# A change to a kernel

A Trainium2 kernel in raw Bass. Each change is traced through the code before it is run; then its result is given, and at the end why.

## The inputs

From the reference program:

~~~python
kernel_name = 'mk_flamingo_gated_d1_seqx_r2_a7fab2'
~~~

The reference program's inputs, by name, type and shape:

~~~text
x: float32 [2, 2048, 512]
ctx_1024: float32 [2, 128, 512]
g_xattn: float32 [1]
g_ffn: float32 [1]
L0_xattn_w_q: float32 [512, 512]
L0_xattn_b_q: float32 [512]
L0_xattn_w_k: float32 [512, 512]
L0_xattn_b_k: float32 [512]
L0_xattn_w_v: float32 [512, 512]
L0_xattn_b_v: float32 [512]
L0_xattn_w_o: float32 [512, 512]
L0_xattn_b_o: float32 [512]
L0_ffn_router_w: float32 [16, 512]
L0_ffn_router_b: float32 [16]
L0_ffn_w1: float32 [16, 512, 2048]
L0_ffn_b1: float32 [16, 2048]
L0_ffn_w2: float32 [16, 2048, 512]
L0_ffn_b2: float32 [16, 512]
~~~

## The kernel

This version passes the check below. Parts that the changes do not touch are left out, as marked.

~~~python
import concourse.bass as bass
from concourse import mybir
from contextlib import ExitStack
F32 = mybir.dt.float32
F32R = mybir.dt.float32r
I32 = mybir.dt.int32
U32 = mybir.dt.uint32
ALU = mybir.AluOpType
ACT = mybir.ActivationFunctionType
AX = mybir.AxisListType
P = 128
D = 512
DC = D // P
H = 16
DH = D // H
HQ = P // DH
KEYS = 128
BATCH = 2
SEQ = 2048
TOK = BATCH * SEQ
GT = 512
TPG = GT // P
G = TOK // GT
GPB = SEQ // GT
NHALF = 2 * TPG
HH = H // 2
SCALE = DH ** -0.5
EPS = 1e-5
E = 16
F = 2048
FU = F // P
CAP = -(-5 * TOK * 2 // (4 * E))
ST = CAP // P
UPL = 2
PAIRS = FU // UPL
NRAW = 4
TABLE = (E + 1) * CAP
assert CAP % P == 0
SLOTS = [
# ... lines 40 to 48 left out
PREP_USES = 6
ITERATIONS = G + 2
LOOP = (2, G - 1)
def uses_of(g):
    def there(u):
        return not isinstance(g, int) or 0 <= g - u[2] < G
    return [u for slot in SLOTS for u in slot if there(u)]
ALL_USES = sum(len(slot) for slot in SLOTS)
LOOP_BASE = PREP_USES + sum(len(uses_of(g)) for g in range(-1, LOOP[0]))
class Work:
    def __init__(self, g):
        self.order = [u[:2] for u in uses_of(g)]
        if isinstance(g, int):
            self.base = PREP_USES + sum(len(uses_of(i)) for i in range(-1, g))
            self.parity = self.base % 2
        else:
            self.base = (g - LOOP[0]) * ALL_USES + LOOP_BASE
            self.parity = LOOP_BASE % 2
        self.g = g
    def has(self, lag):
        return not isinstance(self.g, int) or 0 <= self.g - lag < G
    def bank(self, *use):
        return (self.parity + self.order.index(use)) % 2
    def count(self, *use):
        return self.base + self.order.index(use) + 1
    def count_before(self, *use):
        if isinstance(self.g, int):
            return Work(self.g - 1).count(*use)
        return self.count(*use) - ALL_USES
    def slot(self, j):
        return [u for u in SLOTS[j] if self.has(u[2])]
class Steps:
    def __init__(self, eng, sem):
        self.eng, self.sem, self.base, self.n = eng, sem, 0, 0
    def link(self, ins):
        self.n += 1
        ins.then_inc(self.sem, 1)
        self.eng.wait_ge(self.sem, self.base + self.n)
    def enter(self, base):
        self.base, self.n = base, 0
LINKS_PREP = 2
LINKS_NORM = 14
LINKS_CHOOSE = 4
LINKS_PLACE = 26
def links_of(g):
    def has(lag):
        return not isinstance(g, int) or 0 <= g - lag < G
    return (has(0) * NHALF + has(-1) * LINKS_NORM + has(1) * 2 * LINKS_NORM
            + has(2) * (LINKS_CHOOSE + LINKS_PLACE))
def build(nc, x, ctxT, gx, gf, wqT, bq, wkT, bk, wvT, bv, woT, bo, rwT, rb, w1, b1, w2, b2, out):
    xn_dram = nc.dram_tensor("xn_rows", [TOK + CAP, D], F32, kind="Internal").ap()
    table = nc.dram_tensor("slot_table", [TABLE + 2 * TOK, 2], I32, kind="Internal").ap()
    ctx = ExitStack()
    with ctx:
        def sem(name):
            return ctx.enter_context(nc.semaphore(name))
        psum = ctx.enter_context(nc.psum_tensor("banks", [P, 8, 512], F32))
        def wbank(b):
            return psum[:, 4 + b, :]
        ident = ctx.enter_context(nc.sbuf_tensor("ident", [P, P], F32))
        tgx = ctx.enter_context(nc.sbuf_tensor("tanh_gx", [P, 1], F32))
        tgf = ctx.enter_context(nc.sbuf_tensor("tanh_gf", [P, 1], F32))
        b1_sb = ctx.enter_context(nc.sbuf_tensor("b1_cols", [P, E * FU], F32))
        with ExitStack() as one:
            def sb(name, shape, dt=F32):
                return one.enter_context(nc.sbuf_tensor(name, shape, dt))
# ... lines 115 to 118 left out
            iota_e = sb("iota_e", [P, E])
# ... lines 120 to 122 left out
            tok_f = sb("tok_f", [P, TPG])
            trash_f = sb("trash_f", [P, 2, TPG])
# ... lines 125 to 135 left out
            v_all = sb("v_all", [P, BATCH * D])
            v_cur = sb("v_cur", [P, D])
            x_sb = sb("x_sb", [P, TPG, D])
            xr = sb("xr", [P, TPG, D])
# ... lines 140 to 148 left out
            x2 = sb("x2", [P, 2, D])
            xn2 = sb("xn2", [P, 2, D])
            x2T = sb("x2T", [P, DC, GT])
            stats = sb("stats", [P, TPG, 6])
# ... lines 153 to 157 left out
            nmax = sb("nmax", [P, 2, HH])
# ... lines 159 to 161 left out
            logits = sb("logits", [P, TPG, E])
            top = sb("top", [P, TPG, 8])
            topi = sb("topi", [P, TPG, 8], U32)
            topf = sb("topf", [P, 2, TPG])
            onehot = sb("onehot", [P, 2, TPG, E])
            chosen = sb("chosen", [P, TPG, E])
            run = sb("running_base", [P, TPG + 1, E])
            counts = sb("counts", [P, 2, TPG, E])
            pos = sb("pos", [P, TPG, E])
            prod = sb("prod", [P, 2, TPG, E])
            pk = sb("pk", [P, 2, TPG])
            kept = sb("kept", [P, 2, TPG])
            part = sb("part", [P, 2, TPG])
            dest_f = sb("dest_f", [P, 2, TPG])
            dest = sb("dest", [P, 2, TPG], I32)
            entry = sb("entry", [P, 2, TPG, 2], I32)
            vdiff = sb("vdiff", [P, TPG])
            gexp = sb("gexp", [P, TPG])
            gk = sb("gk", [P, 2, TPG])
            den = sb("den", [P, TPG])
# ... lines 182 to 184 left out
        with ExitStack() as two:
            def sb(name, shape, dt=F32):
                return two.enter_context(nc.sbuf_tensor(name, shape, dt))
# ... lines 188 to 214 left out
        x_loaded = sem("x_loaded")
        xr_loaded = sem("xr_loaded")
        xr_ready = sem("xr_ready")
        dve_step = sem("dve_step")
        xn_ready = sem("xn_ready")
        work_filled = sem("work_filled")
        work_drained = sem("work_drained")
# ... lines 222 to 231 left out
        v_ready = sem("v_ready")
        xn2_ready = sem("xn2_ready")
        x2_stored = [sem(f"x2_stored{i}") for i in range(2)]
        xn2_stored = [sem(f"xn2_stored{i}") for i in range(2)]
        chosen_ready = sem("chosen_ready")
        vdiff_ready = sem("vdiff_ready")
        gexp_done = sem("gexp_done")
        entry_ready = sem("entry_ready")
        scattered = sem("scattered")
        entry_free = sem("entry_free")
# ... lines 242 to 262 left out
        passed = sem("passed")
        b1_taken = sem("b1_taken")
        def wait_apart(eng, s, value):
            eng.wait_ge(s, value)
            eng.sem_inc(passed, 1)
        def first_wait(eng, s, value):
            if not isinstance(value, int) or value > 0:
                eng.wait_ge(s, value)
        def rows_of(t, g):
            return t[bass.ds(g * GT, GT), :].rearrange("(t p) n -> p t n", p=P)
        block = ctx.enter_context(nc.Block())
        @block.sync
        def _(sp):
# ... lines 276 to 290 left out
            for i in range(ST):
                rows = slice(TOK + i * P, TOK + (i + 1) * P)
                sp.dma_start(xn_dram[rows, :], x2[:, 0, :]).then_inc(init_stored, 16)
                sp.dma_start(out[rows, :], x2[:, 0, :]).then_inc(init_stored, 16)
            def loads_and_stores(g):
                w = Work(g)
                if w.has(-1):
                    sp.wait_ge(xn_ready, TPG * g + TPG)
                    sp.dma_start(x_sb[:], rows_of(x, g + 1)).then_inc(x_loaded, 16)
                if w.has(1):
                    for t in range(TPG):
                        rows = bass.ds((g - 1) * GT + t * P, P)
                        sp.wait_ge(work_drained, w.count("O", t))
                        sp.dma_start(out[rows, :], x2[:, t % 2, :]).then_inc(x2_stored[t % 2], 16)
                        if t % 2:
                            for u in (t - 1, t):
                                rows = bass.ds((g - 1) * GT + u * P, P)
                                sp.wait_ge(xn2_ready, (g - 1) * TPG + u + 1)
                                sp.dma_start(xn_dram[rows, :], xn2[:, u % 2, :])\
                                    .then_inc(xn2_stored[u % 2], 16)
                    for i in range(2):
                        sp.wait_ge(x2_stored[i], g * (16 * TPG // 2))
                        sp.wait_ge(xn2_stored[i], g * (16 * TPG // 2))
                    if w.has(0):
                        sp.dma_start(xr[:], rows_of(x, g)).then_inc(xr_loaded, 16)
            for g in range(LOOP[0]):
                loads_and_stores(g)
# ... lines 318 to 362 left out
            def add_bo(g):
                pool.wait_ge(xr_loaded, 16 * g + 16)
                pool.tensor_tensor(xr[:], xr[:], bo_sb[:, None, :].broadcast_to([P, TPG, D]), ALU.add)\
                    .then_inc(xr_ready, 1)
            def scatter(g, t):
                wait_apart(pool, entry_ready, g + 1)
                for k in range(2):
                    pool.indirect_dma_start(
                        out=table[:, :], out_offset=bass.IndirectOffsetOnAxis(ap=dest[:, k, t:t + 1], axis=0),
                        in_=entry[:, k, t, :], in_offset=None).then_inc(scattered, 16)
            def softmax_norm(g, j):
                pool.wait_ge(rinv_ready, NHALF * g + j + 1)
                pool.tensor_tensor(prob[:, j % 2], prob[:, j % 2],
                                   rinv[:, j % 2, :, None].broadcast_to([P, HH, KEYS]), ALU.mult)\
                    .then_inc(prob_ready, 1)
            def step(g):
                w = Work(g)
                for j in range(NHALF):
                    if j >= 1 and w.has(0):
                        softmax_norm(g, j - 1)
                    if j == 0 and w.has(1):
                        softmax_norm(g - 1, NHALF - 1)
                        add_bo(g - 1)
                    if j >= TPG and w.has(2):
                        scatter(g - 2, j - TPG)
                if w.has(2):
                    pool.wait_ge(scattered, (g - 1) * (16 * 2 * TPG))
                    pool.sem_inc(entry_free, 1)
# ... lines 391 to 403 left out
            def load_table(e):
                pool.dma_start(tab_next[:], table[bass.ds(e * CAP, CAP), :].rearrange("(p i) w -> p i w", i=ST))\
                    .then_inc(tab_loaded, 16)
            def gather(e):
                wait_apart(pool, tab_loaded, 16 * e + 16)
                for i in range(ST):
                    pool.indirect_dma_start(
                        out=xg[:, i, :], out_offset=None, in_=xn_dram[:, :],
                        in_offset=bass.IndirectOffsetOnAxis(ap=tab_next[:, i, 0:1], axis=0))\
                        .then_inc(gathered[i], 16)
# ... lines 414 to 444 left out
            def x_hi(w, t):
                act.wait_ge(work_filled, w.count("xT", t))
                act.activation(xnT_h[:, :, t * P:(t + 1) * P],
                               wbank(w.bank("xT", t)).rearrange("p (c n) -> p c n", c=DC), ACT.Copy)\
                    .then_inc(xT_hi, 1)
            def query_hi(w, c):
                act.wait_ge(work_filled, w.count("q", c))
                act.activation(qT_h[:, c, :], wbank(w.bank("q", c)), ACT.Identity,
                               bias=bq_sb[:, c:c + 1]).then_inc(q_hi, 1)
# ... lines 454 to 462 left out
            def take_pT(g, j):
                act.wait_ge(pT_filled, NHALF * g + j + 1)
                h0, t = (j // TPG) * HH, j % TPG
                act.activation(probT[:, h0:h0 + HH, t * P:(t + 1) * P],
                               psum[:, 6:8, :].rearrange("p a (h n) -> p (a h) n", h=HQ), ACT.Copy)\
                    .then_inc(pT_taken, 1)
            def step(g):
                w = Work(g)
                for j in range(NHALF):
                    for kind, i, _ in w.slot(j):
                        if kind == "xT":
                            x_hi(w, i)
                        elif kind == "q":
                            query_hi(w, i)
                        elif kind == "pv":
                            act.wait_ge(work_filled, w.count("pv", i))
                            act.activation(oT_h[:, i, :], wbank(w.bank("pv", i)), ACT.Copy).then_inc(o_hi, 1)
                        elif kind == "rt":
                            act.wait_ge(vdiff_ready, g - 1)
                            act.activation(gexp[:], vdiff[:], ACT.Exp).then_inc(gexp_done, 1)
                    if j < 2 and w.has(1):
                        take_pT(g - 1, NHALF - 2 + j)
                    if j >= 2 and w.has(0):
                        take_pT(g, j - 2)
                    if w.has(0):
                        exps(g, j)
# ... lines 489 to 511 left out
            def rows_hi(e, i):
                act.wait_ge(xg_turned, e * ST + i + 1)
                act.activation(xT_h[:, :, i * P:(i + 1) * P],
                               psum[:, 5 + i % 3, :].rearrange("p (c n) -> p c n", c=DC), ACT.Copy)\
                    .then_inc(xg_hi, 1)
# ... lines 517 to 549 left out
            def take(w, use):
                pe.wait_ge(work_drained, w.count(*use) - 2)
                return wbank(w.bank(*use))
# ... lines 553 to 567 left out
            def turn_x(w, g, t):
                pe.wait_ge(xn_ready, TPG * g + t + 1)
                dst = take(w, ("xT", t))
                for c in range(DC):
                    ins = pe.transpose(dst[:, c * P:(c + 1) * P], xn[:, t % 2, c * P:(c + 1) * P], ident[:])
                ins.then_inc(work_filled, 1)
# ... lines 574 to 619 left out
            def turn_x2(w, g, t):
                pe.wait_ge(xn2_ready, TPG * g + t + 1)
                dst = take(w, ("x2T", t))
                for c in range(DC):
                    ins = pe.transpose(dst[:, c * P:(c + 1) * P], xn2[:, t % 2, c * P:(c + 1) * P], ident[:])
                ins.then_inc(work_filled, 1)
# ... lines 626 to 633 left out
            def count_chosen(w, g):
                pe.wait_ge(chosen_ready, g + 1)
                dst = take(w, ("rt", 0))
                m = chosen[:].rearrange("p t e -> p (t e)")
                pe.matmul(dst[:, 0:TPG * E], before[:], m, start=True, stop=True)
                pe.matmul(dst[:, TPG * E:2 * TPG * E], ones[:], m, start=True, stop=True).then_inc(work_filled, 1)
            def step(g):
                w = Work(g)
                for j in range(NHALF):
                    for kind, i, lag in w.slot(j):
                        if kind == "O":
                            project(w, i)
                        elif kind == "x2T":
                            turn_x2(w, g - lag, i)
                        elif kind == "lg":
                            route_logits(w)
                        elif kind == "xT":
                            turn_x(w, g + 1, i)
                        elif kind == "q":
                            query(w, i)
                        elif kind == "pv":
                            context(w, g - lag, i)
                        elif kind == "rt":
                            count_chosen(w, g - 2)
                    if j < 2 and w.has(1):
                        turn_probs(g - 1, NHALF - 2 + j)
                    if j >= 2 and w.has(0):
                        turn_probs(g, j - 2)
                    if w.has(0):
                        scores(w, g, j)
# ... lines 664 to 728 left out
        def _(dve):
            steps = Steps(dve, dve_step)
            link = steps.link
            def f32(ap):
                return ap.bitcast(F32)
# ... lines 734 to 757 left out
            dve.wait_ge(w_hi, DC + 2)
            dve.tensor_tensor(wq_l[:], raw_w[0], f32(wq_h[:]), ALU.subtract).then_inc(kbd_ready, 1)
            dve.tensor_tensor(wo_l[:], raw_w[3], f32(wo_h[:]), ALU.subtract).then_inc(kbd_ready, 1)
            dve.wait_ge(tanh_done, 2)
            dve.tensor_scalar(bo_sb[:], bo_sb[:], tgx[:, 0:1], None, ALU.mult).then_inc(bo_ready, 1)
            assert steps.n == LINKS_PREP, steps.n
            steps.enter(LINKS_PREP)
            def norm_stats(src, t0, n, to):
                a, b = t0, t0 + n
                mv, rs = to
                for t in range(a, b):
                    ins = dve.bn_stats(stats[:, t, :], src(t))
                link(ins)
                dve.sem_inc(passed, 1)
                for t in range(a, b):
                    ins = dve.bn_aggr(mv[:, t, :], stats[:, t, :])
                link(ins)
                link(dve.tensor_scalar(ve[:, a:b], mv[:, a:b, 1], EPS, None, ALU.add))
                dve.tensor_scalar(nhv[:, a:b], ve[:, a:b], -0.5, None, ALU.mult)
                link(dve.tensor_scalar(nt[:, a:b].bitcast(I32), ve[:, a:b].bitcast(I32), 1, None,
                                       ALU.logical_shift_right))
                link(dve.tensor_scalar(rs[:, a:b].bitcast(I32), nt[:, a:b].bitcast(I32), -1.0, 1597463007.0,
                                       ALU.mult, ALU.add))
                for r in range(3):
                    link(dve.tensor_tensor(nt[:, a:b], rs[:, a:b], rs[:, a:b], ALU.mult))
                    link(dve.tensor_tensor(nt[:, a:b], nt[:, a:b], nhv[:, a:b], ALU.mult))
                    ins = dve.scalar_tensor_tensor(out=rs[:, a:b], in0=nt[:, a:b], scalar=1.5, in1=rs[:, a:b],
                                                   op0=ALU.add, op1=ALU.mult)
                    if r < 2:
                        link(ins)
                link(ins)
            def normalise(dst, src, t, to):
                mv, rs = to
                return dve.tensor_scalar(dst, src, mv[:, t, 0:1], rs[:, t:t + 1], ALU.subtract, ALU.mult)
            def x_stats(g):
                dve.wait_ge(x_loaded, 16 * g + 16)
                norm_stats(lambda t: x_sb[:, t, :], 0, TPG, x_mv)
            def x_norm(t):
                normalise(xn[:, t % 2, :], x_sb[:, t, :], t, x_mv).then_inc(xn_ready, 1)
            def x_lo(w, g, t):
                dve.wait_ge(xT_hi, TPG * g + t + 1)
                ts = slice(t * P, (t + 1) * P)
                dve.tensor_tensor(xnT_l[:, :, ts], wbank(w.bank("xT", t)).rearrange("p (c n) -> p c n", c=DC),
                                  f32(xnT_h[:, :, ts]), ALU.subtract).then_inc(work_drained, 1)
            def query_lo(w, g, c):
                dve.wait_ge(q_hi, DC * g + c + 1)
                dve.scalar_tensor_tensor(out=qT_l[:, c, :], in0=wbank(w.bank("q", c)),
                                         scalar=bq_sb[:, c:c + 1], in1=f32(qT_h[:, c, :]),
                                         op0=ALU.add, op1=ALU.subtract).then_inc(work_drained, 1)
            def context_lo(w, g, c):
                dve.wait_ge(o_hi, DC * g + c + 1)
                dve.tensor_tensor(oT_l[:, c, :], wbank(w.bank("pv", c)), f32(oT_h[:, c, :]),
                                  ALU.subtract).then_inc(work_drained, 1)
            def row_max(g, j):
                b = j % 2
                dve.wait_ge(s_filled, NHALF * g + j + 1)
                link(dve.tensor_reduce(nmax[:, b, :].rearrange("p (a h) -> p a h", a=2),
                                       psum[:, 2 * b:2 * b + 2, :].rearrange("p a (h k) -> p a h k", h=HQ),
                                       AX.X, ALU.max, negate=True))
                dve.tensor_scalar(nbias[:, b, :], nmax[:, b, :], SCALE, None, ALU.mult).then_inc(nbias_ready, 1)
            def reciprocals(g, j):
                b = j % 2
                dve.wait_ge(exp_done, NHALF * g + j + 1)
                dve.reciprocal(rinv[:, b, :], psums[:, b, :]).then_inc(rinv_ready, 1)
            def residual(w, g, t):
                if t == 0:
                    dve.wait_ge(xr_ready, g + 1)
                if t % 2 == 0:
                    first_wait(dve, xn2_ready, g * TPG + t)
                dve.wait_ge(work_filled, w.count("O", t))
                if t >= 2:
                    dve.wait_ge(x2_stored[t % 2], g * (16 * TPG // 2) + 16 * (t // 2))
                dve.scalar_tensor_tensor(out=x2[:, t % 2, :], in0=wbank(w.bank("O", t)), scalar=tgx[:, 0:1],
                                         in1=xr[:, t, :], op0=ALU.mult, op1=ALU.add).then_inc(work_drained, 1)
            def norm_pair(w, g, t):
                dve.wait_ge(work_drained, w.count("O", t))
                norm_stats(lambda u: x2[:, u % 2, :], t - 1, 2, pair_mv)
                for u in (t - 1, t):
                    if u >= 2:
                        dve.wait_ge(xn2_stored[u % 2], g * (16 * TPG // 2) + 16 * (u // 2))
                    normalise(xn2[:, u % 2, :], x2[:, u % 2, :], u, pair_mv).then_inc(xn2_ready, 1)
            def take_x2T(w, t):
                dve.wait_ge(work_filled, w.count("x2T", t))
                dve.tensor_copy(x2T[:, :, t * P:(t + 1) * P],
                                wbank(w.bank("x2T", t)).rearrange("p (c n) -> p c n", c=DC))\
                    .then_inc(work_drained, 1)
            def take_logits(w):
                dve.wait_ge(work_filled, w.count("lg", 0))
                dve.tensor_tensor(logits[:], wbank(w.bank("lg", 0))[:, 0:TPG * E].rearrange(
                    "p (t e) -> p t e", t=TPG), rb_sb[:, None, :].broadcast_to([P, TPG, E]), ALU.add)\
                    .then_inc(work_drained, 1)
            def take_counts(w):
                dve.wait_ge(work_filled, w.count("rt", 0))
                dve.tensor_copy(counts[:].rearrange("p a t e -> p (a t e)"),
                                wbank(w.bank("rt", 0))[:, 0:2 * TPG * E]).then_inc(work_drained, 1)
            def choose(w, g):
                wait_apart(dve, work_drained, w.count("lg", 0))
                for t in range(TPG):
                    ins = dve.max(top[:, t, :], logits[:, t, :])
                link(ins)
                dve.sem_inc(passed, 1)
                for t in range(TPG):
                    ins = dve.max_index(topi[:, t, :], top[:, t, :], logits[:, t, :])
                link(ins)
                dve.tensor_tensor(vdiff[:], top[:, :, 1], top[:, :, 0], ALU.subtract).then_inc(vdiff_ready, 1)
                link(dve.tensor_copy(topf[:], topi[:, :, 0:2].rearrange("p t k -> p k t")))
                for k in range(2):
                    ins = dve.tensor_tensor(onehot[:, k], iota_e[:, None, :].broadcast_to([P, TPG, E]),
                                            topf[:, k, :, None].broadcast_to([P, TPG, E]), ALU.is_equal)
                link(ins)
                dve.tensor_tensor(chosen[:], onehot[:, 0], onehot[:, 1], ALU.add).then_inc(chosen_ready, 1)
            def place(w, g):
                dve.wait_ge(work_drained, w.count("rt", 0))
                for t in range(TPG):
                    link(dve.tensor_tensor(run[:, t + 1, :], run[:, t, :], counts[:, 1, t, :], ALU.add))
                link(dve.tensor_tensor(pos[:], counts[:, 0], run[:, 0:TPG, :], ALU.add))
                dve.tensor_copy(run[:, 0, :], run[:, TPG, :])
                for k in range(2):
                    ins = dve.tensor_tensor(prod[:, k], onehot[:, k], pos[:], ALU.mult)
                link(ins)
                link(dve.tensor_reduce(pk[:], prod[:], AX.X, ALU.add))
                dve.tensor_scalar(kept[:], pk[:], float(CAP), None, ALU.is_lt)
                link(dve.tensor_scalar(part[:], pk[:], float(P), None, ALU.is_ge))
                for m in range(2, ST):
                    link(dve.scalar_tensor_tensor(out=part[:], in0=pk[:], scalar=float(m * P), in1=part[:],
                                                  op0=ALU.is_ge, op1=ALU.add))
                link(dve.tensor_scalar(part[:], part[:], -float(P * ST - 1), None, ALU.mult))
                link(dve.scalar_tensor_tensor(out=dest_f[:], in0=pk[:], scalar=float(ST), in1=part[:],
                                              op0=ALU.mult, op1=ALU.add))
                link(dve.scalar_tensor_tensor(out=dest_f[:], in0=topf[:], scalar=float(CAP), in1=dest_f[:],
                                              op0=ALU.mult, op1=ALU.add))
                link(dve.tensor_tensor(dest_f[:], dest_f[:], trash_f[:], ALU.subtract))
                link(dve.tensor_tensor(dest_f[:], dest_f[:], kept[:], ALU.mult))
                link(dve.tensor_tensor(dest_f[:], dest_f[:], trash_f[:], ALU.add))
                dve.wait_ge(gexp_done, g + 1)
                link(dve.tensor_scalar(den[:], gexp[:], 1.0, None, ALU.add))
                link(dve.reciprocal(gk[:, 0, :], den[:]))
                link(dve.tensor_tensor(gk[:, 1, :], gk[:, 0, :], gexp[:], ALU.mult))
                link(dve.tensor_tensor(gk[:], gk[:], kept[:], ALU.mult))
                link(dve.tensor_tensor(den[:], gk[:, 0, :], gk[:, 1, :], ALU.add))
                link(dve.tensor_scalar(den[:], den[:], 1e-9, None, ALU.add))
                link(dve.reciprocal(den[:], den[:]))
                for k in range(2):
                    ins = dve.tensor_tensor(gk[:, k, :], gk[:, k, :], den[:], ALU.mult)
                link(ins)
                dve.wait_ge(entry_free, g + 1)
                dve.tensor_copy(dest[:], dest_f[:])
                for k in range(2):
                    dve.tensor_copy(entry[:, k, :, 0], tok_f[:])
                link(dve.tensor_scalar(entry[:, :, :, 1].bitcast(F32), gk[:], tgf[:, 0:1], None, ALU.mult))
                dve.tensor_scalar(tok_f[:], tok_f[:], float(GT), None, ALU.add)
                dve.tensor_scalar(trash_f[:], trash_f[:], float(GT), None, ALU.add).then_inc(entry_ready, 1)
                dve.wait_ge(entry_ready, g + 1)
            def step(g, links):
                steps.enter(links)
                w = Work(g)
                for j in range(NHALF):
                    for kind, i, lag in w.slot(j):
                        if kind == "O":
                            residual(w, g - 1, i)
                        elif kind == "x2T":
                            take_x2T(w, i)
                        elif kind == "lg":
                            take_logits(w)
                        elif kind == "xT":
                            x_lo(w, g + 1, i)
                        elif kind == "q":
                            query_lo(w, g - lag, i)
                        elif kind == "pv":
                            context_lo(w, g - lag, i)
                        elif kind == "rt":
                            take_counts(w)
                    if j >= 1 and w.has(0):
                        reciprocals(g, j - 1)
                    if j == 0 and w.has(1):
                        reciprocals(g - 1, NHALF - 1)
                    if w.has(0):
                        row_max(g, j)
                    if j == 0 and w.has(-1):
                        x_stats(g + 1)
                    if 2 <= j < 2 + TPG and w.has(-1):
                        x_norm(j - 2)
                    if j == 1 and w.has(2):
                        choose(w, g - 2)
                    if j == 3 and w.has(0):
                        dve.tensor_scalar(v_cur[:], v_all[:, bass.ds((g // GPB) * D, D)], 1.0, None, ALU.mult)\
                            .then_inc(v_ready, 1)
                    if j == 3 and w.has(2):
                        place(w, g - 2)
                    if j in (4, 6) and w.has(1):
                        norm_pair(w, g - 1, j - 3)
                assert steps.n == links_of(g), (steps.n, links_of(g))
            w = Work(-1)
            x_stats(0)
# ... lines 952 to 979 left out
            def rows_lo(e, i):
                dve.wait_ge(xg_hi, e * ST + i + 1)
                cols = slice(i * P, (i + 1) * P)
                dve.tensor_tensor(xT_l[:, :, cols], psum[:, 5 + i % 3, :].rearrange("p (c n) -> p c n", c=DC),
                                  f32(xT_h[:, :, cols]), ALU.subtract).then_inc(xg_split, 1)
# ... lines 985 to 1004 left out
def _cols(v):
    import numpy as np
    return np.ascontiguousarray(v.reshape(-1, P).T)
def kernel(x, ctx_1024, g_xattn, g_ffn, L0_xattn_w_q, L0_xattn_b_q, L0_xattn_w_k, L0_xattn_b_k, L0_xattn_w_v,
# ... lines 1009 to 1013 left out
    def t(a):
        return np.ascontiguousarray(np.asarray(a).T)
    w1 = np.asarray(L0_ffn_w1).reshape(E, DC, P, PAIRS, UPL, P).transpose(0, 3, 2, 4, 1, 5)
    w2 = np.asarray(L0_ffn_w2).reshape(E, PAIRS, UPL, P, D).transpose(0, 1, 3, 2, 4)
    ins = [
        ("x", np.asarray(x).reshape(TOK, D)),
        ("ctxT", t(np.asarray(ctx_1024).reshape(BATCH * KEYS, D))),
        ("gx", np.asarray(g_xattn).reshape(1, 1)),
        ("gf", np.asarray(g_ffn).reshape(1, 1)),
        ("wqT", t(L0_xattn_w_q)), ("bq", _cols(np.asarray(L0_xattn_b_q))),
# ... lines 1024 to 1034 left out
    for name, a in ins:
        a = np.ascontiguousarray(a)
        arrays["in_" + name] = a
        args.append(nc.dram_tensor("in_" + name, a.shape, mybir.dt.from_np(a.dtype), kind="ExternalInput").ap())
    args.append(nc.dram_tensor("out_rows", [TOK + CAP, D], F32, kind="ExternalOutput").ap())
# ... lines 1040 to 1043 left out
~~~

## The check

Each version is built for the chip and then run in the instruction-level simulator with its race detector on. The run must end, and the outputs must be finite and agree with the reference within bounds. A version can fail by a data race, a semaphore race, a deadlock, NaN or inf, wrong values, a read of memory that it has not written, or a refusal by the build. The simulator fills memory that was never written with NaN and refuses most reads of bytes that still belong to an earlier tile.

## Change 1, to the kernel above

~~~diff
--- before.py
+++ after.py
@@ -46,6 +46,16 @@
     [("x2T", 0, 1), ("O", 3, 1), ("x2T", 1, 1), ("xT", 3, -1)],
     [("q", 0, -1), ("q", 1, -1)],
 ]
+SIDE = [
+    [["x stats 0"], ["x stats 1"], [], ["x stats 2"], [], ["x stats 3"]],
+    [["x mean"], ["x seed"], ["c 0"], ["c 1"], ["c 2"]],
+    [["x root 0"], ["x root 1"], ["x root 2"], ["x norm 0"]],
+    [["p stats 0", "v"], [], ["t 0"], ["t 1"], ["x norm 1", "t 2"]],
+    [["p stats 1", "p mean"], ["p seed"], ["p root 0"], ["x norm 2", "p root 1", "t 3"]],
+    [["r stats 2"], ["p root 2"], ["t 4"], ["p norm 0", "p norm 1", "x norm 3"]],
+    [[], ["r stats 3"], ["r mean"], ["r seed"], ["r root 0"], ["r root 1"]],
+    [["r root 2"], ["r norm 2"], ["r norm 3"], []],
+]
 PREP_USES = 6
 ITERATIONS = G + 2
 LOOP = (2, G - 1)
@@ -80,20 +90,24 @@
 class Steps:
     def __init__(self, eng, sem):
         self.eng, self.sem, self.base, self.n = eng, sem, 0, 0
-    def link(self, ins):
+    def signal(self, ins):
         self.n += 1
         ins.then_inc(self.sem, 1)
+    def wait(self):
         self.eng.wait_ge(self.sem, self.base + self.n)
+    def link(self, ins):
+        self.signal(ins)
+        self.wait()
     def enter(self, base):
         self.base, self.n = base, 0
 LINKS_PREP = 2
-LINKS_NORM = 14
+LINKS_NORM = 13
 LINKS_CHOOSE = 4
-LINKS_PLACE = 26
+LINKS_PLACE = 23
 def links_of(g):
     def has(lag):
         return not isinstance(g, int) or 0 <= g - lag < G
-    return (has(0) * NHALF + has(-1) * LINKS_NORM + has(1) * 2 * LINKS_NORM
+    return (has(0) * NHALF + has(-1) * (TPG + LINKS_NORM) + has(1) * (TPG + 2 * LINKS_NORM)
             + has(2) * (LINKS_CHOOSE + LINKS_PLACE))
 def build(nc, x, ctxT, gx, gf, wqT, bq, wkT, bk, wvT, bv, woT, bo, rwT, rb, w1, b1, w2, b2, out):
     xn_dram = nc.dram_tensor("xn_rows", [TOK + CAP, D], F32, kind="Internal").ap()
@@ -171,7 +185,7 @@
             prod = sb("prod", [P, 2, TPG, E])
             pk = sb("pk", [P, 2, TPG])
             kept = sb("kept", [P, 2, TPG])
-            part = sb("part", [P, 2, TPG])
+            offs = sb("offs", [P, 2, TPG])
             dest_f = sb("dest_f", [P, 2, TPG])
             dest = sb("dest", [P, 2, TPG], I32)
             entry = sb("entry", [P, 2, TPG, 2], I32)
@@ -762,36 +776,38 @@
             dve.tensor_scalar(bo_sb[:], bo_sb[:], tgx[:, 0:1], None, ALU.mult).then_inc(bo_ready, 1)
             assert steps.n == LINKS_PREP, steps.n
             steps.enter(LINKS_PREP)
-            def norm_stats(src, t0, n, to):
-                a, b = t0, t0 + n
-                mv, rs = to
-                for t in range(a, b):
-                    ins = dve.bn_stats(stats[:, t, :], src(t))
-                link(ins)
+            def row_stats(src, t):
+                steps.signal(dve.bn_stats(stats[:, t, :], src))
+            def row_means(to, a, b):
+                steps.wait()
                 dve.sem_inc(passed, 1)
                 for t in range(a, b):
-                    ins = dve.bn_aggr(mv[:, t, :], stats[:, t, :])
-                link(ins)
+                    ins = dve.bn_aggr(to[0][:, t, :], stats[:, t, :])
+                steps.signal(ins)
+            def root_seed(to, a, b):
+                mv, rs = to
+                steps.wait()
                 link(dve.tensor_scalar(ve[:, a:b], mv[:, a:b, 1], EPS, None, ALU.add))
                 dve.tensor_scalar(nhv[:, a:b], ve[:, a:b], -0.5, None, ALU.mult)
                 link(dve.tensor_scalar(nt[:, a:b].bitcast(I32), ve[:, a:b].bitcast(I32), 1, None,
                                        ALU.logical_shift_right))
-                link(dve.tensor_scalar(rs[:, a:b].bitcast(I32), nt[:, a:b].bitcast(I32), -1.0, 1597463007.0,
-                                       ALU.mult, ALU.add))
-                for r in range(3):
-                    link(dve.tensor_tensor(nt[:, a:b], rs[:, a:b], rs[:, a:b], ALU.mult))
-                    link(dve.tensor_tensor(nt[:, a:b], nt[:, a:b], nhv[:, a:b], ALU.mult))
-                    ins = dve.scalar_tensor_tensor(out=rs[:, a:b], in0=nt[:, a:b], scalar=1.5, in1=rs[:, a:b],
-                                                   op0=ALU.add, op1=ALU.mult)
-                    if r < 2:
-                        link(ins)
-                link(ins)
+                steps.signal(dve.tensor_scalar(rs[:, a:b].bitcast(I32), nt[:, a:b].bitcast(I32), -1.0,
+                                               1597463007.0, ALU.mult, ALU.add))
+            def root_round(to, a, b):
+                rs = to[1]
+                steps.wait()
+                link(dve.tensor_tensor(nt[:, a:b], rs[:, a:b], rs[:, a:b], ALU.mult))
+                link(dve.tensor_tensor(nt[:, a:b], nt[:, a:b], nhv[:, a:b], ALU.mult))
+                steps.signal(dve.scalar_tensor_tensor(out=rs[:, a:b], in0=nt[:, a:b], scalar=1.5,
+                                                      in1=rs[:, a:b], op0=ALU.add, op1=ALU.mult))
             def normalise(dst, src, t, to):
                 mv, rs = to
+                steps.wait()
                 return dve.tensor_scalar(dst, src, mv[:, t, 0:1], rs[:, t:t + 1], ALU.subtract, ALU.mult)
-            def x_stats(g):
-                dve.wait_ge(x_loaded, 16 * g + 16)
-                norm_stats(lambda t: x_sb[:, t, :], 0, TPG, x_mv)
+            def x_stats(g, t):
+                if t == 0:
+                    dve.wait_ge(x_loaded, 16 * g + 16)
+                row_stats(x_sb[:, t, :], t)
             def x_norm(t):
                 normalise(xn[:, t % 2, :], x_sb[:, t, :], t, x_mv).then_inc(xn_ready, 1)
             def x_lo(w, g, t):
@@ -811,9 +827,14 @@
             def row_max(g, j):
                 b = j % 2
                 dve.wait_ge(s_filled, NHALF * g + j + 1)
-                link(dve.tensor_reduce(nmax[:, b, :].rearrange("p (a h) -> p a h", a=2),
-                                       psum[:, 2 * b:2 * b + 2, :].rearrange("p a (h k) -> p a h k", h=HQ),
-                                       AX.X, ALU.max, negate=True))
+                steps.signal(dve.tensor_reduce(
+                    nmax[:, b, :].rearrange("p (a h) -> p a h", a=2),
+                    psum[:, 2 * b:2 * b + 2, :].rearrange("p a (h k) -> p a h k", h=HQ),
+                    AX.X, ALU.max, negate=True))
+                return steps.base + steps.n
+            def scale_max(j, found):
+                b = j % 2
+                dve.wait_ge(dve_step, found)
                 dve.tensor_scalar(nbias[:, b, :], nmax[:, b, :], SCALE, None, ALU.mult).then_inc(nbias_ready, 1)
             def reciprocals(g, j):
                 b = j % 2
@@ -829,13 +850,13 @@
                     dve.wait_ge(x2_stored[t % 2], g * (16 * TPG // 2) + 16 * (t // 2))
                 dve.scalar_tensor_tensor(out=x2[:, t % 2, :], in0=wbank(w.bank("O", t)), scalar=tgx[:, 0:1],
                                          in1=xr[:, t, :], op0=ALU.mult, op1=ALU.add).then_inc(work_drained, 1)
-            def norm_pair(w, g, t):
+            def x2_stats(w, t):
                 dve.wait_ge(work_drained, w.count("O", t))
-                norm_stats(lambda u: x2[:, u % 2, :], t - 1, 2, pair_mv)
-                for u in (t - 1, t):
-                    if u >= 2:
-                        dve.wait_ge(xn2_stored[u % 2], g * (16 * TPG // 2) + 16 * (u // 2))
-                    normalise(xn2[:, u % 2, :], x2[:, u % 2, :], u, pair_mv).then_inc(xn2_ready, 1)
+                row_stats(x2[:, t % 2, :], t)
+            def x2_norm(g, t):
+                if t >= 2:
+                    dve.wait_ge(xn2_stored[t % 2], g * (16 * TPG // 2) + 16 * (t // 2))
+                normalise(xn2[:, t % 2, :], x2[:, t % 2, :], t, pair_mv).then_inc(xn2_ready, 1)
             def take_x2T(w, t):
                 dve.wait_ge(work_filled, w.count("x2T", t))
                 dve.tensor_copy(x2T[:, :, t * P:(t + 1) * P],
@@ -850,105 +871,147 @@
                 dve.wait_ge(work_filled, w.count("rt", 0))
                 dve.tensor_copy(counts[:].rearrange("p a t e -> p (a t e)"),
                                 wbank(w.bank("rt", 0))[:, 0:2 * TPG * E]).then_inc(work_drained, 1)
-            def choose(w, g):
-                wait_apart(dve, work_drained, w.count("lg", 0))
-                for t in range(TPG):
-                    ins = dve.max(top[:, t, :], logits[:, t, :])
-                link(ins)
-                dve.sem_inc(passed, 1)
-                for t in range(TPG):
-                    ins = dve.max_index(topi[:, t, :], top[:, t, :], logits[:, t, :])
-                link(ins)
-                dve.tensor_tensor(vdiff[:], top[:, :, 1], top[:, :, 0], ALU.subtract).then_inc(vdiff_ready, 1)
-                link(dve.tensor_copy(topf[:], topi[:, :, 0:2].rearrange("p t k -> p k t")))
-                for k in range(2):
-                    ins = dve.tensor_tensor(onehot[:, k], iota_e[:, None, :].broadcast_to([P, TPG, E]),
-                                            topf[:, k, :, None].broadcast_to([P, TPG, E]), ALU.is_equal)
-                link(ins)
-                dve.tensor_tensor(chosen[:], onehot[:, 0], onehot[:, 1], ALU.add).then_inc(chosen_ready, 1)
-            def place(w, g):
-                dve.wait_ge(work_drained, w.count("rt", 0))
-                for t in range(TPG):
-                    link(dve.tensor_tensor(run[:, t + 1, :], run[:, t, :], counts[:, 1, t, :], ALU.add))
-                link(dve.tensor_tensor(pos[:], counts[:, 0], run[:, 0:TPG, :], ALU.add))
-                dve.tensor_copy(run[:, 0, :], run[:, TPG, :])
-                for k in range(2):
-                    ins = dve.tensor_tensor(prod[:, k], onehot[:, k], pos[:], ALU.mult)
-                link(ins)
-                link(dve.tensor_reduce(pk[:], prod[:], AX.X, ALU.add))
-                dve.tensor_scalar(kept[:], pk[:], float(CAP), None, ALU.is_lt)
-                link(dve.tensor_scalar(part[:], pk[:], float(P), None, ALU.is_ge))
-                for m in range(2, ST):
-                    link(dve.scalar_tensor_tensor(out=part[:], in0=pk[:], scalar=float(m * P), in1=part[:],
-                                                  op0=ALU.is_ge, op1=ALU.add))
-                link(dve.tensor_scalar(part[:], part[:], -float(P * ST - 1), None, ALU.mult))
-                link(dve.scalar_tensor_tensor(out=dest_f[:], in0=pk[:], scalar=float(ST), in1=part[:],
-                                              op0=ALU.mult, op1=ALU.add))
-                link(dve.scalar_tensor_tensor(out=dest_f[:], in0=topf[:], scalar=float(CAP), in1=dest_f[:],
-                                              op0=ALU.mult, op1=ALU.add))
-                link(dve.tensor_tensor(dest_f[:], dest_f[:], trash_f[:], ALU.subtract))
-                link(dve.tensor_tensor(dest_f[:], dest_f[:], kept[:], ALU.mult))
-                link(dve.tensor_tensor(dest_f[:], dest_f[:], trash_f[:], ALU.add))
-                dve.wait_ge(gexp_done, g + 1)
-                link(dve.tensor_scalar(den[:], gexp[:], 1.0, None, ALU.add))
-                link(dve.reciprocal(gk[:, 0, :], den[:]))
-                link(dve.tensor_tensor(gk[:, 1, :], gk[:, 0, :], gexp[:], ALU.mult))
-                link(dve.tensor_tensor(gk[:], gk[:], kept[:], ALU.mult))
-                link(dve.tensor_tensor(den[:], gk[:, 0, :], gk[:, 1, :], ALU.add))
-                link(dve.tensor_scalar(den[:], den[:], 1e-9, None, ALU.add))
-                link(dve.reciprocal(den[:], den[:]))
-                for k in range(2):
-                    ins = dve.tensor_tensor(gk[:, k, :], gk[:, k, :], den[:], ALU.mult)
-                link(ins)
-                dve.wait_ge(entry_free, g + 1)
-                dve.tensor_copy(dest[:], dest_f[:])
-                for k in range(2):
-                    dve.tensor_copy(entry[:, k, :, 0], tok_f[:])
-                link(dve.tensor_scalar(entry[:, :, :, 1].bitcast(F32), gk[:], tgf[:, 0:1], None, ALU.mult))
-                dve.tensor_scalar(tok_f[:], tok_f[:], float(GT), None, ALU.add)
-                dve.tensor_scalar(trash_f[:], trash_f[:], float(GT), None, ALU.add).then_inc(entry_ready, 1)
-                dve.wait_ge(entry_ready, g + 1)
+            def choose(w, part):
+                if part == 0:
+                    wait_apart(dve, work_drained, w.count("lg", 0))
+                    for t in range(TPG):
+                        ins = dve.max(top[:, t, :], logits[:, t, :])
+                    steps.signal(ins)
+                elif part == 1:
+                    steps.wait()
+                    dve.sem_inc(passed, 1)
+                    for t in range(TPG):
+                        ins = dve.max_index(topi[:, t, :], top[:, t, :], logits[:, t, :])
+                    steps.signal(ins)
+                else:
+                    steps.wait()
+                    dve.tensor_tensor(vdiff[:], top[:, :, 1], top[:, :, 0], ALU.subtract).then_inc(vdiff_ready, 1)
+                    link(dve.tensor_copy(topf[:], topi[:, :, 0:2].rearrange("p t k -> p k t")))
+                    for k in range(2):
+                        ins = dve.tensor_tensor(onehot[:, k], iota_e[:, None, :].broadcast_to([P, TPG, E]),
+                                                topf[:, k, :, None].broadcast_to([P, TPG, E]), ALU.is_equal)
+                    link(ins)
+                    dve.tensor_tensor(chosen[:], onehot[:, 0], onehot[:, 1], ALU.add).then_inc(chosen_ready, 1)
+            def place(w, g, part):
+                if part == 0:
+                    dve.wait_ge(work_drained, w.count("rt", 0))
+                    for t in range(TPG):
+                        link(dve.tensor_tensor(run[:, t + 1, :], run[:, t, :], counts[:, 1, t, :], ALU.add))
+                    steps.signal(dve.tensor_tensor(pos[:], counts[:, 0], run[:, 0:TPG, :], ALU.add))
+                elif part == 1:
+                    steps.wait()
+                    dve.tensor_copy(run[:, 0, :], run[:, TPG, :])
+                    for k in range(2):
+                        ins = dve.tensor_tensor(prod[:, k], onehot[:, k], pos[:], ALU.mult)
+                    link(ins)
+                    link(dve.tensor_reduce(pk[:], prod[:], AX.X, ALU.add))
+                    dve.tensor_scalar(kept[:], pk[:], float(CAP), None, ALU.is_lt)
+                    steps.signal(dve.tensor_scalar(offs[:], pk[:], float(P), None, ALU.is_ge))
+                elif part == 2:
+                    steps.wait()
+                    for m in range(2, ST):
+                        link(dve.scalar_tensor_tensor(out=offs[:], in0=pk[:], scalar=float(m * P), in1=offs[:],
+                                                      op0=ALU.is_ge, op1=ALU.add))
+                    link(dve.tensor_scalar(offs[:], offs[:], -float(P * ST - 1), None, ALU.mult))
+                    link(dve.scalar_tensor_tensor(out=dest_f[:], in0=pk[:], scalar=float(ST), in1=offs[:],
+                                                  op0=ALU.mult, op1=ALU.add))
+                    steps.signal(dve.scalar_tensor_tensor(out=dest_f[:], in0=topf[:], scalar=float(CAP),
+                                                          in1=dest_f[:], op0=ALU.mult, op1=ALU.add))
+                elif part == 3:
+                    steps.wait()
+                    dve.wait_ge(gexp_done, g + 1)
+                    link(dve.tensor_scalar(den[:], gexp[:], 1.0, None, ALU.add))
+                    dve.tensor_tensor(dest_f[:], dest_f[:], trash_f[:], ALU.subtract)
+                    link(dve.reciprocal(gk[:, 0, :], den[:]))
+                    dve.tensor_tensor(dest_f[:], dest_f[:], kept[:], ALU.mult)
+                    link(dve.tensor_tensor(gk[:, 1, :], gk[:, 0, :], gexp[:], ALU.mult))
+                    dve.tensor_tensor(dest_f[:], dest_f[:], trash_f[:], ALU.add)
+                    link(dve.tensor_tensor(gk[:], gk[:], kept[:], ALU.mult))
+                    steps.signal(dve.tensor_tensor(den[:], gk[:, 0, :], gk[:, 1, :], ALU.add))
+                else:
+                    steps.wait()
+                    link(dve.tensor_scalar(den[:], den[:], 1e-9, None, ALU.add))
+                    link(dve.reciprocal(den[:], den[:]))
+                    for k in range(2):
+                        ins = dve.tensor_tensor(gk[:, k, :], gk[:, k, :], den[:], ALU.mult)
+                    link(ins)
+                    dve.wait_ge(entry_free, g + 1)
+                    dve.tensor_copy(dest[:], dest_f[:])
+                    for k in range(2):
+                        dve.tensor_copy(entry[:, k, :, 0], tok_f[:])
+                    link(dve.tensor_scalar(entry[:, :, :, 1].bitcast(F32), gk[:], tgf[:, 0:1], None, ALU.mult))
+                    dve.tensor_scalar(tok_f[:], tok_f[:], float(GT), None, ALU.add)
+                    dve.tensor_scalar(trash_f[:], trash_f[:], float(GT), None, ALU.add).then_inc(entry_ready, 1)
+            def piece(w, g, name):
+                what, *rest = name.split()
+                i = int(rest[-1]) if rest and rest[-1].isdigit() else None
+                if what == "v":
+                    if w.has(0):
+                        dve.tensor_scalar(v_cur[:], v_all[:, bass.ds((g // GPB) * D, D)], 1.0, None, ALU.mult)\
+                            .then_inc(v_ready, 1)
+                elif what == "c":
+                    if w.has(2):
+                        choose(w, i)
+                elif what == "t":
+                    if w.has(2):
+                        place(w, g - 2, i)
+                elif w.has({"x": -1, "p": 1, "r": 1}[what]):
+                    to, a, b = {"x": (x_mv, 0, TPG), "p": (pair_mv, 0, 2), "r": (pair_mv, 2, 4)}[what]
+                    if rest[0] == "stats":
+                        x_stats(g + 1, i) if what == "x" else x2_stats(w, i)
+                    elif rest[0] == "mean":
+                        row_means(to, a, b)
+                    elif rest[0] == "seed":
+                        root_seed(to, a, b)
+                    elif rest[0] == "root":
+                        root_round(to, a, b)
+                    else:
+                        x_norm(i) if what == "x" else x2_norm(g - 1, i)
+            def drain(w, g, kind, i, lag):
+                if kind == "O":
+                    residual(w, g - 1, i)
+                elif kind == "x2T":
+                    take_x2T(w, i)
+                elif kind == "lg":
+                    take_logits(w)
+                elif kind == "xT":
+                    x_lo(w, g + 1, i)
+                elif kind == "q":
+                    query_lo(w, g - lag, i)
+                elif kind == "pv":
+                    context_lo(w, g - lag, i)
+                elif kind == "rt":
+                    take_counts(w)
             def step(g, links):
                 steps.enter(links)
                 w = Work(g)
                 for j in range(NHALF):
-                    for kind, i, lag in w.slot(j):
-                        if kind == "O":
-                            residual(w, g - 1, i)
-                        elif kind == "x2T":
-                            take_x2T(w, i)
-                        elif kind == "lg":
-                            take_logits(w)
-                        elif kind == "xT":
-                            x_lo(w, g + 1, i)
-                        elif kind == "q":
-                            query_lo(w, g - lag, i)
-                        elif kind == "pv":
-                            context_lo(w, g - lag, i)
-                        elif kind == "rt":
-                            take_counts(w)
+                    *after_use, before_scaling, at_end = SIDE[j]
+                    for use, pieces in zip(SLOTS[j], after_use):
+                        if w.has(use[2]):
+                            drain(w, g, *use)
+                        for name in pieces:
+                            piece(w, g, name)
                     if j >= 1 and w.has(0):
                         reciprocals(g, j - 1)
                     if j == 0 and w.has(1):
                         reciprocals(g - 1, NHALF - 1)
                     if w.has(0):
-                        row_max(g, j)
-                    if j == 0 and w.has(-1):
-                        x_stats(g + 1)
-                    if 2 <= j < 2 + TPG and w.has(-1):
-                        x_norm(j - 2)
-                    if j == 1 and w.has(2):
-                        choose(w, g - 2)
-                    if j == 3 and w.has(0):
-                        dve.tensor_scalar(v_cur[:], v_all[:, bass.ds((g // GPB) * D, D)], 1.0, None, ALU.mult)\
-                            .then_inc(v_ready, 1)
-                    if j == 3 and w.has(2):
-                        place(w, g - 2)
-                    if j in (4, 6) and w.has(1):
-                        norm_pair(w, g - 1, j - 3)
+                        found = row_max(g, j)
+                    for name in before_scaling:
+                        piece(w, g, name)
+                    if w.has(0):
+                        scale_max(j, found)
+                    for name in at_end:
+                        piece(w, g, name)
                 assert steps.n == links_of(g), (steps.n, links_of(g))
             w = Work(-1)
-            x_stats(0)
+            for t in range(TPG):
+                x_stats(0, t)
+            row_means(x_mv, 0, TPG)
+            root_seed(x_mv, 0, TPG)
+            for _ in range(3):
+                root_round(x_mv, 0, TPG)
             for t in range(TPG):
                 if t >= 2:
                     x_lo(w, 0, t - 2)
~~~

### Trace

1. The hunks in diff order.
 - `SIDE`: a new table of eight rows. Each row has one list of pieces per use of `SLOTS[j]`, then a before-scaling list and an at-end list.
 - `Steps`: `link` is split into `signal` and `wait`. `LINKS_NORM` goes 14 to 13, `LINKS_PLACE` 26 to 23, and `links_of` gains `TPG` twice. Semaphore: `dve_step`.
 - `part` becomes `offs`, same shape [P, 2, TPG].
 - `norm_stats` becomes `row_stats`, `row_means`, `root_seed`, `root_round`; `normalise` gains a wait. Buffers: `stats`, `ve`, `nhv`, `nt`, the mv/rs pairs.
 - `row_max` is split from `scale_max`. Buffers: `nmax`, `nbias`, PSUM banks 0 to 3.
 - `norm_pair` becomes `x2_stats` and `x2_norm`. Buffers: `x2`, `xn2`; semaphores `work_drained`, `xn2_stored`, `xn2_ready`.
 - `choose` and `place` are cut into parts; the final wait on `entry_ready` goes.
 - `piece`, `drain` and a new `step` interleave the pieces with the drains. The prologue spells out the first norm.

2. Shape of `SIDE`. `*after_use, before_scaling, at_end = SIDE[j]` leaves 4, 3, 2, 3, 2, 2, 4, 2 lists for the uses, 22 in all. The kinds are xT, q, pv, O, x2T at four each, plus lg and rt: also 22. The two visible rows, with 4 and 2 uses, agree with `SIDE[6]` and `SIDE[7]`, so `zip` drops nothing there. Rows 0 to 5 of `SLOTS` are left out.

3. Step counts. One norm gives mean 1, seed 3, three rounds of 3: 13. For x there are 4 stats besides; for the two pairs, 2 stats each, which is `TPG + 2 * LINKS_NORM`. `CAP` is 640 and `ST` is 5. `place` gives 4+1, then 1+1+1, then 3+1+1+1, then 5, then 1+1+1+1: 23. `choose` gives 1+1+2 = 4. The assertion on `steps.n` holds.

4. Does delayed waiting on `dve_step` let a wait pass early? All its increments come from VectorE instructions, and the Trainium skill's PSUM page describes that queue as strict FIFO. `scale_max` waits for the exact count `found` of its own reduction. `steps.wait()` waits for the newest signal, so it covers all older ones. No early pass appears.

5. Scratch sharing. x statistics, seed and rounds occupy slots 0 to 2 (`"x root 2"` in slot 2). The pair rounds begin with `"p stats 0"` in slot 3. `ve`, `nhv` and `nt` are thus taken up by the p pair after the last x round. `r stats 2` in slot 5 writes `stats[:, 2, :]`, while p rounds use `nt[:, 0:2]` and `nhv[:, 0:2]`. The r seed in slot 6 uses columns 2 and 3. The ranges are separate.

6. Where is each O drained? `x2_stats` waits for `w.count("O", t)`, and p stats 0 and 1 come in slots 3 and 4, r stats 2 after the first use of slot 5, r stats 3 after `("O", 3, 1)` in slot 6. The row holding O 2 is not printed but can be fixed from the old code. The old `residual` for `t = 2` executes `first_wait(dve, xn2_ready, g * TPG + t)`, and the old `norm_pair` that supplies the first two increments ran at the end of j = 4, on the same engine. O 2 in slots 0 to 4 would have made the old kernel wait for its own later instruction. Slots 6 and 7 are visible and hold no O 2. So O 2 is in slot 5.

7. Does that wait still have its increments ahead of it? `residual` keeps the line:
 `if t % 2 == 0: first_wait(dve, xn2_ready, g * TPG + t)`.
 No hunk touches it. The increments are now in `x2_norm`: `normalise(xn2[...], ...).then_inc(xn2_ready, 1)`. The placement is `SIDE[5] = [["r stats 2"], ["p root 2"], ["t 4"], ["p norm 0", "p norm 1", "x norm 3"]]`. With two uses, `["t 4"]` is before scaling and the last list is `at_end`. Both p norms thus follow all drains of slot 5.

8. Iteration g = 1 by hand, the first with `has(1)`. `residual` receives group 0.
 - Slot 3: O 0 drains; `first_wait` has value 0 and emits nothing. p stats 0 follows.
 - Slot 4: O 1 drains with no `xn2_ready` wait, since t is odd. p stats 1, mean, seed, roots 0 and 1 follow. `xn2_ready` stands at 0.
 - Slot 5: `drain` for O 2 calls `residual(w, 0, 2)`, which issues `wait_ge(xn2_ready, 2)`.
 VectorE holds there. The instructions that raise `xn2_ready` to 1 and 2 lie later in the same VectorE stream, after p root 2, `reciprocals`, `row_max` and `scale_max`. No other printed line increments `xn2_ready`.

9. Can another engine release it? SyncE after storing x2 rows 0 and 1 waits `sp.wait_ge(xn2_ready, (g - 1) * TPG + u + 1)`, that is 1, and holds too. TensorE's `turn_x2` waits for the same semaphore. Both only consume it. A middle trip is the same: for group 3, the wait is 14, and 12 increments exist from groups 0 to 2; the last group behaves alike. The engine never gets past the first occurrence.

10. The wait guards real data. O 2 writes `x2[:, 0, :]`, because `t % 2` is 0, and p norm 0 later reads `x2[:, 0, :]` expecting row tile 0. The order conflicts with the two-slot buffer as well as with the semaphore.

11. Anything met earlier? `v_cur` is rewritten after the first use of slot 3 rather than at the end of j = 3. In iteration 1 that could overtake the value products of group 0. p stats 0 just before it waits for O 0, a projection of the whole context, which needs the four `pv` drains; `project` and `context` are left out, but the `o_hi` and `work_drained` chain points to that order.

12. Prologue and x norms. `x_stats(0, t)` four times, mean, seed, three rounds, then `normalise` waits for the last signal. The x norms stay at the ends of slots 2 to 5, as before. `xn[:, t % 2, :]` is refilled at the same distance from its transposes.

13. `bn_aggr` and `max_index` still have `dve.sem_inc(passed, 1)` between the wait and themselves. The operands of the new calls match the old ones in type and memory. `offs` is first written by `is_ge` in part 1, before its reads in part 2.

14. Removed `dve.wait_ge(entry_ready, g + 1)`: `tok_f` and `trash_f` are next touched by part 3 or 4 of the next iteration, many waited steps later. This first matters at iteration 2, which is not reached.

15. Weighing: the self-wait of step 8 holds on every schedule and is met in iteration 1, before the routing pieces run. The possible overtaking in step 11 closes on the O 0 dependence as far as printed. The forecast is that the run stops with VectorE waiting for `xn2_ready` to reach 2.

Verdict before the run: it deadlocks (chance of passing: 3 in 100).

### Result

The version deadlocked.

~~~text
DeadlockException: Deadlock detected!
simulate(): machine quiescent with 8 timeline(s) still parked — deadlock:
  Core 0: DVE waits for an instruction of its own.
  The program has branches, so an instruction said to be still to come may never run.
  Core 0: DVE is stuck at I-4412 (EventSemaphore, just before kernel.py:851): xn2_ready (Sem127) is 0 and must be >= 2. DVE I-4431 (TensorScalarPtr, kernel.py:806) would add 1, but comes 10 instructions after this wait, on the same engine; 15 more instructions would add to it.
  Core 0: SP is stuck at I-89 (DMACopy, kernel.py:323): xn2_ready (Sem127) is 0 and must be >= 1. DVE I-4431 (TensorScalarPtr, kernel.py:806) would add 1, but comes 10 instructions after I-4412, where DVE is stuck; 15 more instructions would add to it.
  Core 0: PL is stuck at I-438 (TensorTensor, kernel.py:389): rinv_ready (Sem125) is 12 and must be >= 13. DVE I-4425 (Reciprocal, kernel.py:842) would add 1, but comes 7 instructions after I-4412, where DVE is stuck; 19 more instructions would add to it.
  Core 0: ACT is stuck at I-1002 (EventSemaphore, just before kernel.py:472): nbias_ready (Sem120) is 13 and must be >= 14. DVE I-4429 (TensorScalarPtr, kernel.py:838) would add 1, but comes 9 instructions after I-4412, where DVE is stuck; 18 more instructions would add to it.
  Core 0: PE is stuck at I-2176 (EventSemaphore, just before kernel.py:638): xn2_ready (Sem127) is 0 and must be >= 1. DVE I-4431 (TensorScalarPtr, kernel.py:806) would add 1, but comes 10 instructions aft
~~~

## Trying a fix

Step 8 found it: DVE at I-4412 has xn2_ready 0 and needs 2; its own I-4431 supplies the first increment. SP and PE need 1. A repair can put `p root 2` and both p norms ahead of O 2; the end of slot 4 is their old place.

~~~diff
--- before.py
+++ after.py
@@ -52,6 +52,7 @@
     [["x root 0"], ["x root 1"], ["x root 2"], ["x norm 0"]],
     [["p stats 0", "v"], [], ["t 0"], ["t 1"], ["x norm 1", "t 2"]],
-    [["p stats 1", "p mean"], ["p seed"], ["p root 0"], ["x norm 2", "p root 1", "t 3"]],
-    [["r stats 2"], ["p root 2"], ["t 4"], ["p norm 0", "p norm 1", "x norm 3"]],
+    [["p stats 1", "p mean"], ["p seed"], ["p root 0"],
+     ["x norm 2", "p root 1", "p root 2", "p norm 0", "p norm 1", "t 3"]],
+    [["r stats 2"], [], ["t 4"], ["x norm 3"]],
     [[], ["r stats 3"], ["r mean"], ["r seed"], ["r root 0"], ["r root 1"]],
     [["r root 2"], ["r norm 2"], ["r norm 3"], []],
~~~

Both increments now precede O 2 on VectorE, and p norm 0 reads `x2[:, 0, :]` before O 2 overwrites it. List counts per row and `dve_step` totals stay the same. Routing starts one iteration later than the old stop, so its later `entry_ready` and the dropped wait at its end are untried, and lines left out could hide a fault there. The printed waits show no new cycle, which makes a pass likely. Chance of passing: 82 in 100.

The patched version passed the check.

The run confirms the cause and the order: with the p norms ahead of O 2, iteration 2 and its routing pass too, though the patched version was not run on a chip. The patch cures the fault, because both increments that O 2 waits for now stand ahead of its wait, and p norm 0 reads its row tile before O 2 refills the slot. It gives up one part of the interleaving: `p root 2` leaves the drains of slot 5, and both p norms leave the end of that slot, for the end of slot 4. The two edited rows were tested only together.

## Why change 1 failed

An in-order engine may wait only for increments that other engines make or that stand earlier in its own stream. The rule comes from the code: `first_wait(dve, xn2_ready, g * TPG + t)` stands in VectorE's stream, and so does each instruction that raises `xn2_ready`.

Before the change, `norm_pair` ran for the first pair at the end of j = 4. Both increments, and the reads of the two `x2` slots, were thus ahead of O 2 in slot 5.

A chip would hang too: the rule comes from the code, and the Trainium skill's page on hangs lists unsatisfiable semaphore waits as a cause.

The trace in hindsight. The forecast was right, and steps 6 to 8 decided it.

Recounted: `LINKS_NORM` 13, `LINKS_PLACE` 23, 22 uses, and the middle trip's wait of 14 against 12 all hold.

The result bears out the slot of O 2, which step 6 inferred from the old order because rows 0 to 5 of `SLOTS` are left out. It also agrees with step 9 that SP and PE only consume the semaphore. Step 11 rests on the left-out `project` and `context`. The removed `entry_ready` wait, first due in iteration 2, was not reached before the stop. The patched version leaves the early `v_cur` rewrite and that removal as they were, and it passed.

To carry over. When work on one in-order engine is cut into pieces and moved later, check each wait on that same engine for the semaphore those pieces raise: its increments must still come earlier in the stream, and the buffer slot it guards must be read before it is refilled.
